# A change to a kernel

A Trainium2 kernel in raw Bass. Each change is traced through the code before it is run; then its result is given, and at the end why.

## The inputs

The reference program's inputs, by name, type and shape:

~~~text
dense_ctx: float32 [512, 16]
ids: int32 [512, 50]
tbl_0: float32 [1250, 300]
tbl_1: float32 [12500, 300]
tbl_2: float32 [1250, 300]
tbl_3: float32 [1250, 300]
tbl_4: float32 [1000, 300]
tbl_5: float32 [1000, 300]
tbl_6: float32 [1250, 300]
tbl_7: float32 [12500, 300]
tbl_8: float32 [12500, 300]
tbl_9: float32 [1250, 300]
tbl_10: float32 [1000, 300]
tbl_11: float32 [1250, 300]
tbl_12: float32 [12500, 300]
tbl_13: float32 [1000, 300]
tbl_14: float32 [1250, 300]
tbl_15: float32 [1250, 300]
tbl_16: float32 [1250, 300]
tbl_17: float32 [1250, 300]
tbl_18: float32 [1250, 300]
tbl_19: float32 [12500, 300]
tbl_20: float32 [1000, 300]
tbl_21: float32 [1000, 300]
tbl_22: float32 [1250, 300]
tbl_23: float32 [1250, 300]
tbl_24: float32 [1000, 300]
tbl_25: float32 [1000, 300]
tbl_26: float32 [1250, 300]
tbl_27: float32 [12500, 300]
tbl_28: float32 [1250, 300]
tbl_29: float32 [1000, 300]
tbl_30: float32 [1000, 300]
tbl_31: float32 [1000, 300]
tbl_32: float32 [1000, 300]
tbl_33: float32 [1000, 300]
tbl_34: float32 [1250, 300]
tbl_35: float32 [1000, 300]
tbl_36: float32 [1000, 300]
tbl_37: float32 [1250, 300]
tbl_38: float32 [1000, 300]
tbl_39: float32 [1250, 300]
tbl_40: float32 [1000, 300]
tbl_41: float32 [1000, 300]
tbl_42: float32 [1000, 300]
tbl_43: float32 [1250, 300]
tbl_44: float32 [1250, 300]
tbl_45: float32 [1250, 300]
tbl_46: float32 [1000, 300]
tbl_47: float32 [1000, 300]
tbl_48: float32 [1000, 300]
tbl_49: float32 [1000, 300]
r_label_embedding: float32 [512, 200, 300]
W_top1: float32 [216, 512]
b_top1: float32 [512]
W_top2: float32 [512, 256]
b_top2: float32 [256]
W_top3: float32 [256, 1]
L0_rec_w1: float32 [300, 8]
L0_rec_b1: float32 [8]
L0_rec_w2: float32 [8, 1]
L0_rec_w3: float32 [300, 8]
L0_rec_b3: float32 [8]
L0_rec_w4: float32 [8, 1]
L0_rec_w5: float32 [600, 300]
L0_rec_b5: float32 [300]
L0_rec_w6: float32 [300, 300]
L0_rec_b6: float32 [300]
L0_rec_w7: float32 [44850, 300]
L0_rec_b7: float32 [300]
L0_rec_w8: float32 [600, 300]
L0_rec_b8: float32 [300]
L0_rec_v: float32 [300, 4]
~~~

## The kernel

This version passes the check below. Lines that stand in the diff are not repeated here, as marked.

~~~python
from contextlib import ExitStack
import numpy as np
import concourse.bass as bass
from concourse import mybir
F32 = mybir.dt.float32
F32R = mybir.dt.float32r
I32 = mybir.dt.int32
ALU = mybir.AluOpType
ACT = mybir.ActivationFunctionType
AX = mybir.AxisListType
P = 128
B, F, E, K = 512, 50, 300, 200
T = 8
C = 4
BT = B // P
EC, ECH = 3, E // 3
CTX, H1, H2 = 16, 512, 256
KZ = K // 2
# ... lines 19 to 46 stand in the diff
            return ctx.enter_context(nc.sbuf_tensor(name, shape, dt))
        def pb(name, shape):
            return ctx.enter_context(nc.psum_tensor(name, shape, F32))
        def sem(name):
            return ctx.enter_context(nc.semaphore(name))
        stream = sb("stream", [P, GR, GF * E])
        vi, vj = (stream[:, FG, n * ROUNDS * TR * C:(n + 1) * ROUNDS * TR * C]
                  .rearrange("p (n c) -> p n c", c=C) for n in range(2))
        raw = sb("raw", [P, 2, TH * E])
# ... lines 56 to 72 stand in the diff
        junk = flat[:, part(JR * E)].rearrange("p (r e) -> p r e", r=JR)
        w5 = flat[0:ECH, part(2 * EC * E)].rearrange("p (c e) -> p c e", c=2 * EC)
        w6 = flat[0:ECH, part(EC * E)].rearrange("p (c e) -> p c e", c=EC)
        taken[0] = 0
        wt1 = flat[0:KZ, part(2 * H1)].rearrange("p (c n) -> p c n", c=2)
        wt1c = flat[0:CTX, part(H1)]
        ctxT = flat[0:CTX, part(B)]
        wt2 = flat[:, part(4 * H2)].rearrange("p (c n) -> p c n", c=4)
        wt3, bt1, bt2 = flat[:, part(2)], flat[:, part(4)], flat[:, part(2)]
        f7s = flat[:, part(E)]
        f7T = flat[0:ECH, part(EC * P)].rearrange("p (c b) -> p c b", c=EC)
        zT = flat[0:KZ, part(2 * P)].rearrange("p (c b) -> p c b", c=2)
# ... lines 85 to 101 stand in the diff
        pr = sb("pr", [P, 2, 2, F])
        absum = sb("absum", [P, F])
        padded = sb("padded", [P, F], I32)
        padrow = sb("padrow", [P, F])
        nmax = sb("nmax", [P, 2])
        psum_ = sb("psum_", [P, 2])
# ... lines 108 to 114 stand in the diff
        s_v = sem("v_loaded")
        s_wa = sem("w5_w6_w8_loaded")
        s_top = sem("top_weights_loaded")
        s_gat = [sem(f"gathered_{n}") for n in range(GR)]
        s_raw = [sem(f"w7_loaded_{s}") for s in range(2)]
        s_wh = sem("w7_high_ready")
        s_wl = sem("w7_low_ready")
        s_lab = [sem(f"labels_loaded_{s}") for s in range(LR)]
        s_ident = sem("ident_ready")
        s_wsp = sem("score_weights_summed")
        s_wsc = sem("score_weights_ready")
        s_g = sem("g_ready")
        s_gp = sem("g_product_ready")
        s_jf = sem("junk_free")
        s_ajf = sem("act_junk_free")
        s_df = sem("diag_free")
        s_sc = sem("scores_ready")
        s_e1 = sem("score_exp_ready")
        s_ab = sem("abs_ready")
        s_ms = sem("mask_steps")
        s_mx = sem("max_ready")
        s_p = sem("softmax_exp_ready")
        s_rd = sem("rden_ready")
        s_d = [sem("diag1_ready"), sem("diag2_ready")]
# ... lines 139 to 149 stand in the diff
        s_o8t = sem("o8_taken")
        s_lu = sem("labels_used")
        s_z = sem("z_ready")
        s_zt = sem("z_taken")
# ... lines 154 to 168 stand in the diff
            sp.dma_start(wsw, a["w13"]).then_inc(s_pre, 16)
            sp.dma_start(vi, a["vi"]).then_inc(s_v, 16)
            sp.dma_start(vj, a["vj"]).then_inc(s_v, 16)
            sp.dma_start(w5, a["w5"].rearrange("(c p) e -> p c e", p=ECH)).then_inc(s_wa, 16)
            sp.dma_start(w6, a["w6"].rearrange("(c p) e -> p c e", p=ECH)).then_inc(s_wa, 16)
            sp.dma_start(w8[:, :, :], a["w8"].rearrange("(c p) e -> p c e", p=ECH)).then_inc(s_wa, 16)
# ... lines 175 to 191 stand in the diff
            sp.dma_start(wt2, a["wt2"].rearrange("(c p) n -> p c n", p=P)).then_inc(s_top, 16)
            sp.dma_start(wt3, a["wt3"]).then_inc(s_top, 16)
            sp.dma_start(bt1, a["bt1"]).then_inc(s_top, 16)
            sp.dma_start(bt2, a["bt2"]).then_inc(s_top, 16)
            with sp.Fori(1, CHUNKS // LR) as r:
                for s in range(LR):
                    sp.wait_ge(s_lu, LR * (r - 1) + s + 1)
                    sp.dma_start(stream[:, s, :], a["lab"][bass.ds(LR * r + s, 1), :, :].rearrange("c p n -> (c p) n"))\
                      .then_inc(s_lab[s], 16)
# ... lines 201 to 207 stand in the diff
            pool.wait_ge(s_ident, 2)
            pool.affine_select(out=ident[:, :], in_=ident[:, :], compare_op=ALU.not_equal, fill=1.0, base=0,
                               pattern=[[-1, P]], channel_multiplier=1).then_inc(s_ident, 1)
            pool.wait_ge(s_ids, 16)
            for t in range(BT):
                for f in range(F):
                    slot, _ = group(t, f // GF)
                    if f % GF == 0:
                        n = FG * t + f // GF
                        if n == FG:
                            pool.wait_ge(s_g, 1)
                        if n >= GR:
                            pool.wait_ge(s_df, GF * (n - GR + 1) + DR)
                    at = f % GF * E
                    pool.indirect_dma_start(stream[:, slot, at:at + E], None, a[f"tbl_{f}"],
                                            bass.IndirectOffsetOnAxis(ids[:, t, f:f + 1], 0)).then_inc(s_gat[slot], 16)
            with pool.Fori(0, ROUNDS) as r:
                for s in range(2):
# ... lines 226 to 232 stand in the diff
            dve.tensor_tensor(vi, vi, vj, ALU.mult).then_inc(s_gp, 1)
            dve.wait_ge(s_gp, 1)
            dve.tensor_reduce(g[:, :], vi, AX.X, ALU.add).then_inc(s_g, 1)
            dve.wait_ge(s_wsp, 1)
            for n in range(2):
                dve.tensor_copy(wsc[:, n, :], acc[:, n, 0:E + 1]).then_inc(s_wsc, 1)
            dve.wait_ge(s_wsc, 2)
            def score(t, grp, i, j):
                slot, _ = group(t, grp)
                f = DR * i + j
                for s in range(2):
                    dve.wait_ge(s_jf, scored(t) + 2 * (GF * grp + f) + s + 1)
                    dve.scalar_tensor_tensor(junk[:, s, :], stream[:, slot, bass.ds(f * E, E)], 1.0,
                                             wsc[:, s, 0:E], ALU.mult, ALU.mult,
                                             accum_out=sa[:, s, bass.ds(GF * grp + f, 1)]).then_inc(s_jf, 1)
            def softmax(t):
                dve.wait_ge(s_ab, t + 1)
                dve.tensor_scalar(padded[:, :], absum[:, :], 0.0, None, ALU.is_equal).then_inc(s_ms, 1)
                dve.wait_ge(s_ms, 4 * t + 1)
                dve.wait_ge(s_e1, 2 * (t + 1))
                for s in range(2):
                    dve.copy_predicated(es[:, s, :], padded[:, :], padrow[:, :]).then_inc(s_ms, 1)
                dve.wait_ge(s_ms, 4 * t + 3)
                dve.tensor_reduce(nmax[:, :], es[:, :, :], AX.X, ALU.max).then_inc(s_ms, 1)
                dve.wait_ge(s_ms, 4 * t + 4)
                dve.tensor_scalar(nmax[:, :], nmax[:, :], -1.0, None, ALU.mult).then_inc(s_mx, 1)
                dve.wait_ge(s_p, 2 * (t + 1))
                dve.reciprocal(rden[:, t % 2, :], psum_[:, :]).then_inc(s_rd, 1)
            for t in range(-1, BT):
                for grp in range(FG):
                    if t + 1 < BT:
                        slot, count = group(t + 1, grp)
                        dve.wait_ge(s_gat[slot], count)
                    if t < 0:
                        with dve.Fori(0, 2) as i:
                            for j in range(DR):
                                score(0, grp, i, j)
                        continue
                    if t == 0:
                        dve.wait_ge(s_ident, 3)
                    with dve.Fori(0, 2) as i:
                        for j in range(DR):
                            f = GF * grp + DR * i + j
                            dve.wait_ge(s_df, F * t + f + 1)
                            dve.tensor_scalar(diag[:, j, 0, :], ident[:, :], pr[:, t % 2, 0, bass.ds(f, 1)], None,
                                              ALU.mult).then_inc(s_d[0], 1)
                            if t + 1 < BT:
# ... lines 280 to 307 stand in the diff
                        t = 2 * h + c // LC
                        dve.wait_ge(s_o8, t + 1)
                        dve.wait_ge(s_zt, t + 1)
                        dve.tensor_tensor(o8[:, :], po8[:, 0:E], o6[:, bass.ds(t, 1), :].rearrange("p t e -> p (t e)"),
                                          ALU.add).then_inc(s_o8t, 1)
                        dve.wait_ge(s_o8t, t + 1)
                    dve.wait_ge(s_lab[c % LR], 16 * (2 * LC // LR * h + c // LR + 1))
                    for k in range(LK):
                        sl = stream[:, c % LR, k * E:(k + 1) * E]
                        col = c % LC * LK + k
# ... lines 318 to 324 stand in the diff
                slot, _ = group(t, grp)
                f = DR * i + j
                act.wait_ge(s_ajf, F * t + GF * grp + f + 1)
                act.activation(ajunk, stream[:, slot, bass.ds(f * E, E)], ACT.Abs,
                               accum_out=absum[:, bass.ds(GF * grp + f, 1)]).then_inc(s_ajf, 1)
            def softmax(t):
                act.wait_ge(s_ajf, F * (t + 1) + 1)
                act.nop().then_inc(s_ab, 1)
                act.wait_ge(s_jf, scored(t + 1) + JR)
                for s in range(2):
                    act.activation(es[:, s, :], sa[:, s, :], ACT.Exp, bias=wsc[:, s, E:E + 1]).then_inc(s_e1, 1)
                act.wait_ge(s_mx, t + 1)
                for s in range(2):
                    act.activation(pr[:, t % 2, s, :], es[:, s, :], ACT.Exp, bias=nmax[:, s:s + 1],
                                   accum_out=psum_[:, s:s + 1]).then_inc(s_p, 1)
                act.wait_ge(s_p, 2 * (t + 1))
            def chunks(ap):
                return ap.rearrange("p (c b) -> p c b", b=P)
            def tail(t, n):
                if n:
                    act.wait_ge(s_tp, (STEPS - 1) * t + n)
                if n == 0:
                    act.wait_ge(s_pool, t + 1)
                    act.wait_ge(s_rd, t + 1)
                    for s in range(2):
# ... lines 350 to 360 stand in the diff
                    ins = act.activation(f6s, xp[:, 1, 0:E], ACT.Copy)
                elif n == 5:
                    ins = act.activation(f6T, chunks(xp[0:ECH, 0, 0:EC * P]), ACT.Copy)
                elif n == 6:
                    ins = act.activation(o6[:, t, :], xp[:, 2, 0:E], ACT.Copy)
                ins.then_inc(s_te, 1)
            for t in range(-1, BT):
                if t >= 1:
                    tail(t - 1, 0)
                for grp in range(FG):
                    if t + 1 < BT:
                        slot, count = group(t + 1, grp)
                        act.wait_ge(s_gat[slot], count)
                        if t >= 0:
                            act.wait_ge(s_ms, 4 * (t + 1))
                    with act.Fori(0, 2) as i:
                        for j in range(DR):
                            f = GF * grp + DR * i + j
                            if t >= 0:
                                act.wait_ge(s_df, F * t + f + 1)
                                act.wait_ge(s_ident, 3)
                                act.activation(diag[:, j, 1, :], ident[:, :], ACT.Copy,
                                               scale=pr[:, t % 2, 1, bass.ds(f, 1)]).then_inc(s_d[1], 1)
                            if t + 1 < BT:
                                absum_of(t + 1, grp, i, j)
                    if t >= 1:
                        tail(t - 1, grp + 1)
                if t >= 1:
                    tail(t - 1, FG + 1)
                if t + 1 < BT:
                    softmax(t + 1)
            for n in range(STEPS):
# ... lines 393 to 428 stand in the diff
                act.activation(f7T, chunks(xp[0:ECH, 0, 0:EC * P]), ACT.Copy).then_inc(s_che, 1)
            def tower(t):
                act.wait_ge(s_ml, 4 * t + 1)
                act.activation(zT, chunks(xp[0:KZ, 0, 0:2 * P]), ACT.Copy).then_inc(s_mle, 1)
                act.wait_ge(s_top, 16 * 7)
                act.wait_ge(s_ml, 4 * t + 2)
                for m in range(4):
                    ins = act.activation(h1T[:, m, :], xp[:, 1, m * P:(m + 1) * P], ACT.Relu, bias=bt1[:, m:m + 1])
                ins.then_inc(s_mle, 1)
                act.wait_ge(s_ml, 4 * t + 3)
                for m in range(2):
                    ins = act.activation(h2T[:, m, :], xp[:, 2, m * P:(m + 1) * P], ACT.Relu, bias=bt2[:, m:m + 1])
                ins.then_inc(s_mle, 1)
                act.wait_ge(s_ml, 4 * t + 4)
                act.activation(y_sb[:, bass.ds(t * P, P)], xp[0:1, 0, 0:P], ACT.Copy).then_inc(s_mle, 1)
            act.wait_ge(s_cf, TR * (ROUNDS - 1) + TLAST + CR)
            chain(0)
            with act.Fori(0, BT - 1) as t:
                act.wait_ge(s_o8, t + 1)
# ... lines 448 to 454 stand in the diff
                ins = pe.matmul(acc[:, n, 0:E + 1], w12[:, n, :], wsw[:, n, :], start=True, stop=True)
            ins.then_inc(s_wsp, 1)
            pe.wait_ge(s_ident, 3)
            pe.wait_ge(s_wa, 16 * 7)
            pe.wait_ge(s_wsc, 2)
            pe.nop().then_inc(s_df, DR)
            pe.nop().then_inc(s_cf, CR)
            pe.nop().then_inc(s_ajf, 1)
            pe.nop().then_inc(s_zt, 1)
            def weighted(t, grp, i, j, start, stop):
                slot, _ = group(t, grp)
                f = DR * i + j
                for s in range(2):
                    pe.wait_ge(s_d[s], F * t + GF * grp + f + 1)
                    ins = pe.matmul(acc[:, 2 * (t % 2) + s, 0:E], diag[:, j, s, :], stream[:, slot, bass.ds(f * E, E)],
                                    start=start, stop=stop, skip_group_check=True)
                ins.then_inc(s_df, 1)
            def tail(t, n):
                pe.wait_ge(s_te, STEPS * t + n)
                if n == 1:
                    for s in range(2):
                        for c in range(EC):
# ... lines 477 to 483 stand in the diff
                    bank, row, left, right = {2: (2, 0, qT, w5), 4: (1, 1, hT, w6), 6: (2, 3, f6T, w8)}[n]
                    count = 2 * EC if n == 2 else EC
                    pe.matmul(xp[:, bank, 0:E], ones[:, :], brow[:, row, :], start=True, stop=False)
                    for c in range(count):
                        ins = pe.matmul(xp[:, bank, 0:E], left[:, c, :], right[:, c, :], start=False,
                                        stop=c == count - 1)
                ins.then_inc(s_tp, 1)
            for t in range(BT):
                for grp in range(FG):
                    slot, count = group(t, grp)
                    pe.wait_ge(s_gat[slot], count)
                    if grp in (0, FG - 1):
                        for f in range(GF):
                            weighted(t, grp, f // DR, f % DR, grp == 0 and f == 0, grp > 0 and f == GF - 1)
                    else:
                        with pe.Fori(0, 2) as i:
                            for j in range(DR):
                                weighted(t, grp, i, j, False, False)
                    if t >= 1:
                        tail(t - 1, grp + 1)
                pe.wait_ge(s_df, F * (t + 1) + DR)
                pe.nop().then_inc(s_pool, 1)
                if t >= 1:
                    tail(t - 1, STEPS - 1)
            for n in range(1, STEPS):
                tail(BT - 1, n)
# ... lines 510 to 543 stand in the diff
                    ins = pe.transpose(xp[0:ECH, 0, c * P:(c + 1) * P], f7s[:, c * ECH:(c + 1) * ECH], ident[:, :])
                ins.then_inc(s_ch, 1)
                pe.wait_ge(s_che, 2 * t + 2)
                if not isinstance(t, int):
                    pe.wait_ge(s_o8t, t)
                for c in range(EC):
                    ins = pe.matmul(po8[:, 0:E], f7T[:, c, :], w8[:, EC + c, :], start=c == 0, stop=c == EC - 1)
                ins.then_inc(s_o8, 1)
            def tower(t):
                pe.wait_ge(s_lu, LC * (t + 1))
                for c in range(2):
                    ins = pe.transpose(xp[0:KZ, 0, c * P:(c + 1) * P], z[:, c * KZ:(c + 1) * KZ], ident[:, :])
                ins.then_inc(s_ml, 1)
                pe.wait_ge(s_ml, 4 * t + 1)
                pe.nop().then_inc(s_zt, 1)
                pe.wait_ge(s_mle, 4 * t + 1)
                pe.wait_ge(s_top, 16 * 7)
                for m in range(4):
                    ms = slice(m * P, (m + 1) * P)
                    for c in range(2):
                        pe.matmul(xp[:, 1, ms], wt1[:, c, ms], zT[:, c, :], start=c == 0, stop=False)
                    ins = pe.matmul(xp[:, 1, ms], wt1c[:, ms], ctxT[:, bass.ds(t * P, P)], start=False, stop=True)
                ins.then_inc(s_ml, 1)
                pe.wait_ge(s_mle, 4 * t + 2)
                for m in range(2):
                    for c in range(4):
                        ins = pe.matmul(xp[:, 2, m * P:(m + 1) * P], wt2[:, c, m * P:(m + 1) * P], h1T[:, c, :],
                                        start=c == 0, stop=c == 3)
                ins.then_inc(s_ml, 1)
                pe.wait_ge(s_mle, 4 * t + 3)
                for c in range(2):
                    ins = pe.matmul(xp[0:1, 0, 0:P], wt3[:, c:c + 1], h2T[:, c, :], start=c == 0, stop=c == 1)
                ins.then_inc(s_ml, 1)
                pe.wait_ge(s_mle, 4 * t + 4)
            chain(0)
            with pe.Fori(0, BT - 1) as t:
                chain(t + 1)
                tower(t)
            tower(BT - 1)
def layout(inputs):
# ... lines 584 to 592 stand in the diff
    d["w7"] = w7[halves].reshape(ROUNDS, 2, P, TH * E)
# ... lines 594 to 600 stand in the diff
    d["w24"] = np.stack([np.repeat(f[f"L0_rec_w{n}"], P, 1) for n in (2, 4)], 1)
    for n in (5, 6, 8):
        d[f"w{n}"] = f[f"L0_rec_w{n}"]
    for n in (5, 6, 7, 8):
        d[f"b{n}"] = f[f"L0_rec_b{n}"]
    d["lab"] = f["r_label_embedding"].reshape(BT, P, LC, LK * E).transpose(0, 2, 1, 3).reshape(BT * LC, P, LK * E)
    d["wt1"], d["wt2"] = f["W_top1"], f["W_top2"]
    d["wt3"] = np.ascontiguousarray(f["W_top3"].reshape(2, P).T)
    d["bt1"] = np.ascontiguousarray(f["b_top1"].reshape(4, P).T)
    d["bt2"] = np.ascontiguousarray(f["b_top2"].reshape(2, P).T)
    d["ctxT"] = np.ascontiguousarray(f["dense_ctx"].T)
    return {k: np.ascontiguousarray(x) for k, x in d.items()}
def kernel(**inputs):
    import concourse.bacc as bacc
    from concourse.bass_utils import run_bass_kernel_spmd
    nc = bacc.Bacc("TRN2", target_bir_lowering=False, num_devices=1)
    arrays = layout({k: np.asarray(v) for k, v in inputs.items()})
    aps = {k: nc.dram_tensor(f"in_{k}", v.shape, mybir.dt.from_np(v.dtype), kind="ExternalInput").ap()
           for k, v in arrays.items()}
    out = nc.dram_tensor("out_y", (B, 1), F32, kind="ExternalOutput").ap()
    build(nc, aps, out)
    r = run_bass_kernel_spmd(nc, [{f"in_{k}": v for k, v in arrays.items()}], core_ids=[0])
    return r.results[0]["out_y"]
~~~

## The check

Each version is built for the chip and then run in the instruction-level simulator with its race detector on. The run must end, and the outputs must be finite and agree with the reference within bounds. A version can fail by a data race, a semaphore race, a deadlock, NaN or inf, wrong values, a read of memory that it has not written, or a refusal by the build. The simulator fills memory that was never written with NaN and refuses most reads of bytes that still belong to an earlier tile.

## Change 1, to the kernel above

~~~diff
--- before.py
+++ after.py
@@ -19,28 +19,38 @@
 PAD = float(np.float32(-2 ** 32 + 1))
 PAIRS = E * (E - 1) // 2
 DG, TP = 5, 125
-TR = DG * E // TP
-ROUNDS = -(-PAIRS // (DG * E))
-LAST = PAIRS - (ROUNDS - 1) * DG * E
-TLAST = -(-LAST // TP)
-PLAST = LAST - (TLAST - 1) * TP
-HW = E + E // 2
+MIX = 2 * TP
+MR = (E - MIX) // 2
+TR = 2 + 2 * DG
+ROUNDS = E // 2 // DG
+TLAST = TR - 1
+HD = E + E // 2
+REP = HD - MIX
+assert MR * DG == TP and ROUNDS * DG * 2 == E
 TH = TR // 2
 GF = 10
 FG = F // GF
 GR = 8
 DR = 5
 JR = 2
-XB = 3
-CR = 3
+XB = 4
+CR = 4
 LK = 10
 LR = 8
 LC = K // LK
 assert TR % XB == 0 and TR % CR == 0 and (2 * LC) % LR == 0 and LK == GF and GF == 2 * DR and DR * 2 % JR == 0
+def block(k):
+    if k < 2:
+        return k, None
+    return (2, k - 2) if k < 2 + DG else (3, (k - 1 - DG) % DG)
 def pair_order():
-    q = np.arange(ROUNDS * DG * E)
-    i, d = q % E, q // E + 1
-    return i, (i + d) % E, q < PAIRS
+    p = np.arange(TP)
+    row = np.stack([MIX + MR * k + p // DG if k < 2 else TP * (block(k)[0] - 2) + p for k in range(TR)])
+    shift = np.stack([p % DG if k < 2 else 0 * p + block(k)[1] for k in range(TR)])
+    step = DG * (1 + np.arange(ROUNDS))[:, None, None]
+    i, j, n = (row + shift) + 0 * step, row + step, row + 0 * step
+    there = (step - shift < E // 2) | (n < TP) | (n >= E - (E // 2 - TP))
+    return i % E, j % E, there
 def build(nc, a, out):
     with ExitStack() as ctx:
         def sb(name, shape, dt=F32):
@@ -56,17 +66,17 @@
         w7h = sb("w7h", [P, 2, TH * E], F32R)
         w7l = sb("w7l", [P, 2, TH * E], F32R)
         q_sb = raw[:, 1, 0:2 * E].rearrange("p (a e) -> p a e", a=2)
-        f6s = q_sb[:, 0, :]
+        f6s, h_sb = q_sb[:, 0, :], q_sb[:, 1, :]
         qT = raw[0:ECH, 1, 2 * E:2 * E + 2 * EC * P].rearrange("p (c b) -> p c b", c=2 * EC)
         hT, f6T = qT[:, 0:EC, :], qT[:, EC:2 * EC, :]
         w12 = raw[0:T, 1, 0:2 * P].rearrange("p (a n) -> p a n", a=2)
         wsw = raw[0:T, 1, 2 * P:2 * P + 2 * (E + 1)].rearrange("p (a n) -> p a n", a=2)
-        cross = sb("cross", [P, BT, DG * E])
-        flat = cross[:, :, :].rearrange("p t n -> p (t n)")
+        first = sb("first", [P, TR, B])
+        flat = first[:, :, :].rearrange("p t n -> p (t n)")
         taken = [0]
         def part(n):
             taken[0] += n
-            assert taken[0] <= BT * DG * E
+            assert taken[0] <= TR * B
             return slice(taken[0] - n, taken[0])
         diag = flat[:, part(DR * 2 * P)].rearrange("p (r a n) -> p r a n", r=DR, a=2)
         wsc = flat[:, part(2 * (E + 1))].rearrange("p (a n) -> p a n", a=2)
@@ -85,17 +95,16 @@
         h1T = flat[:, part(4 * P)].rearrange("p (c b) -> p c b", c=4)
         h2T = flat[:, part(2 * P)].rearrange("p (c b) -> p c b", c=2)
         y_sb = flat[0:1, part(B)]
-        crossTh = sb("crossTh", [P, CR, B], F32R)
-        crossTl = sb("crossTl", [P, CR, B], F32R)
+        z, o8 = flat[:, part(K)], flat[:, part(E)]
+        second = sb("second", [P, 4, B])
+        crossh = sb("crossh", [P, CR, B], F32R)
+        crossl = sb("crossl", [P, CR, B], F32R)
         w8 = sb("w8", [ECH, 2 * EC, E])
-        hh = sb("hh", [P, BT, HW])
         o6 = sb("o6", [P, BT, E])
         g = sb("g", [P, ROUNDS * TR])
         ident = sb("ident", [P, P])
         brow = sb("brow", [1, 4, E])
         ones = sb("ones", [1, P])
-        z = sb("z", [P, K])
-        o8 = sb("o8", [P, E])
         ids = sb("ids", [P, BT, F], I32)
         sa = sb("sa", [P, 2, F])
         es = sb("es", [P, 2, F])
@@ -108,7 +117,7 @@
         rden = sb("rden", [P, 2, 2])
         acc = pb("acc", [P, BT, 512])
         xp = pb("xp", [P, XB, 512])
-        po8 = pb("po8", [P, 512])
+        po8 = xp[:, XB - 1, :]
         ajunk = po8[:, 0:E]
         s_ids = sem("ids_loaded")
         s_pre = sem("pool_weights_loaded")
@@ -139,11 +148,13 @@
         s_pool = sem("pools_summed")
         s_te = sem("tail_evacuated")
         s_tp = sem("tail_products")
+        s_hw = sem("h_written")
+        s_fi = sem("first_factors_loaded")
+        s_se = [sem(f"second_factors_loaded_{n}") for n in range(4)]
         s_cr = sem("cross_ready")
-        s_xt = sem("cross_transposed")
-        s_ch_ = sem("crossT_high_ready")
-        s_cl = sem("crossT_low_ready")
-        s_cf = sem("crossT_free")
+        s_crh = sem("cross_high_ready")
+        s_cl = sem("cross_low_ready")
+        s_cf = sem("cross_free")
         s_ch = sem("chain_products")
         s_che = sem("chain_evacuated")
         s_o8 = sem("o8_summed")
@@ -154,15 +165,19 @@
         s_ml = sem("tower_products")
         s_mle = sem("tower_evacuated")
         s_out = sem("out_written")
-        block = ctx.enter_context(nc.Block())
+        h_plain = nc.dram_tensor("h_plain", (HD, B), F32, kind="Internal").ap()
+        h_copies = nc.dram_tensor("h_copies", (REP, DG, B), F32, kind="Internal").ap()
+        engines = ctx.enter_context(nc.Block())
         def scored(t):
             return 2 * F * t
         def group(t, n):
             n = FG * t + n
             return n % GR, 16 * GF * (n // GR + 1)
+        HWRITES = 6
         STEPS = 7
         CHUNKS = BT * LC
-        @block.sync
+        AHEAD = 2
+        @engines.sync
         def _(sp):
             sp.dma_start(ids[:, :, :], a["ids"].rearrange("(t p) f -> p t f", p=P)).then_inc(s_ids, 16)
             sp.dma_start(w12, a["w24"]).then_inc(s_pre, 16)
@@ -175,17 +190,65 @@
             for n, name in enumerate(("b5", "b6", "b7", "b8")):
                 sp.dma_start(brow[0:1, n, :], a[name].rearrange("(o e) -> o e", o=1)).then_inc(s_wa, 16)
             sp.dma_start(raw[:, 0, :], a["w7"][0, 0]).then_inc(s_raw[0], 16)
-            sp.wait_ge(s_pool, BT)
-            for s in range(LR):
-                sp.dma_start(stream[:, s, :], a["lab"][s]).then_inc(s_lab[s], 16)
+            def copies(ap):
+                return ap.unsqueeze(1).broadcast_to([ap.shape[0], DG, ap.shape[1]])
+            for t in range(BT):
+                bs = slice(t * P, (t + 1) * P)
+                sp.wait_ge(s_te, STEPS * t + 4)
+                sp.dma_start(h_plain[0:E, bs].rearrange("(c p) b -> p c b", p=ECH), hT).then_inc(s_hw, 16)
+                sp.dma_start(h_plain[E:E + ECH, bs], hT[:, 0, :]).then_inc(s_hw, 16)
+                sp.dma_start(h_plain[E + ECH:HD, bs], hT[0:HD - E - ECH, 1, :]).then_inc(s_hw, 16)
+                at = E - MIX
+                sp.dma_start(h_copies[0:at, :, bs], copies(hT[ECH - at:ECH, 2, :])).then_inc(s_hw, 16)
+                sp.dma_start(h_copies[at:at + ECH, :, bs], copies(hT[:, 0, :])).then_inc(s_hw, 16)
+                sp.dma_start(h_copies[at + ECH:REP, :, bs], copies(hT[0:REP - at - ECH, 1, :])).then_inc(s_hw, 16)
+            def second_factors(r, n):
+                if n < 2:
+                    src = h_copies[bass.ds(DG * r + DG + MR * n, MR), :, :].rearrange("r a b -> (r a) b")
+                else:
+                    src = h_plain[bass.ds(DG * r + DG + TP * (n - 2), TP), :]
+                sp.dma_start(second[0:TP, n, :], src).then_inc(s_se[n], 16)
+            def first_factors(k):
+                n, shift = block(k)
+                if k < 2:
+                    src = bass.AP(h_plain.tensor, (MIX + MR * k) * B, [[B, MR], [B, DG], [1, B]])
+                else:
+                    src = h_plain[TP * (n - 2) + shift:TP * (n - 1) + shift, :]
+                sp.dma_start(first[0:TP, k, :], src).then_inc(s_fi, 16)
+            sp.wait_ge(s_hw, 16 * HWRITES * BT)
+            sp.wait_ge(s_tp, (STEPS - 1) * (BT - 1) + 4)
+            for n, k in ((0, 0), (1, 1), (2, 2)):
+                second_factors(0, n)
+                first_factors(k)
             sp.wait_ge(s_te, STEPS * BT)
             sp.dma_start(raw[:, 1, :], a["w7"][0, 1]).then_inc(s_raw[1], 16)
-            with sp.Fori(1, ROUNDS) as r:
-                for s in range(2):
-                    sp.wait_ge(s_wl, 2 * r + s - 1)
-                    sp.dma_start(raw[:, s, :], a["w7"][bass.ds(r, 1), s, :, :].rearrange("r p n -> (r p) n"))\
-                      .then_inc(s_raw[s], 16)
-            sp.wait_ge(s_xt, TR * (ROUNDS - 1) + TLAST)
+            for k in range(3, TR):
+                first_factors(k)
+                if k == DG:
+                    second_factors(0, 3)
+            def w7_half(r, s):
+                sp.wait_ge(s_wl, 2 * r + s - 1)
+                src = a["w7"][r, s] if isinstance(r, int) else a["w7"][bass.ds(r, 1), s, :, :].rearrange("r p n -> (r p) n")
+                sp.dma_start(raw[:, s, :], src).then_inc(s_raw[s], 16)
+            def round_loads(r, more):
+                sp.wait_ge(s_cr, TR * (r - 1) + 2)
+                second_factors(r, 0)
+                second_factors(r, 1)
+                w7_half(r, 1)
+                sp.wait_ge(s_cr, TR * (r - 1) + 2 + DG)
+                second_factors(r, 2)
+                if more:
+                    w7_half(r + 1, 0)
+                sp.wait_ge(s_cr, TR * r)
+                second_factors(r, 3)
+            w7_half(1, 0)
+            for r in range(1, LR + 1):
+                round_loads(r, True)
+                sp.dma_start(stream[:, r - 1, :], a["lab"][r - 1]).then_inc(s_lab[r - 1], 16)
+            with sp.Fori(LR + 1, ROUNDS - 1) as r:
+                round_loads(r, True)
+            round_loads(ROUNDS - 1, False)
+            sp.wait_ge(s_cr, TR * (ROUNDS - 1) + TLAST)
             sp.dma_start(wt1, a["wt1"][0:K, :].rearrange("(c p) n -> p c n", p=KZ)).then_inc(s_top, 16)
             sp.dma_start(wt1c, a["wt1"][K:K + CTX, :]).then_inc(s_top, 16)
             sp.dma_start(ctxT, a["ctxT"]).then_inc(s_top, 16)
@@ -201,7 +264,7 @@
             sp.wait_ge(s_mle, 4 * BT)
             sp.dma_start(out.rearrange("b o -> o b"), y_sb).then_inc(s_out, 16)
             sp.wait_ge(s_out, 16)
-        @block.gpsimd
+        @engines.gpsimd
         def _(pool):
             pool.memset(ident[:, :], 0.0).then_inc(s_ident, 1)
             pool.memset(ones[:, :], 1.0).then_inc(s_ident, 1)
@@ -226,7 +289,7 @@
                     pool.wait_ge(s_wh, 2 * r + s + 1)
                     pool.tensor_tensor(w7l[:, s, :], raw[:, s, :], w7h[:, s, :].bitcast(F32), ALU.subtract)\
                         .then_inc(s_wl, 1)
-        @block.vector
+        @engines.vector
         def _(dve):
             dve.memset(padrow[:, :], PAD).then_inc(s_jf, JR)
             dve.wait_ge(s_v, 32)
@@ -280,28 +343,35 @@
                                 score(t + 1, grp, i, j)
                 if t + 1 < BT:
                     softmax(t + 1)
-            def product(r, d):
-                dve.tensor_tensor(cross[:, :, d * E:(d + 1) * E], hh[:, :, 0:E],
-                                  hh[:, :, bass.ds(DG * r + d + 1, E)], ALU.mult).then_inc(s_cr, 1)
-            def low(r, k, rows):
+            def cross(r, k):
+                n, place = TR * r + k, block(k)[0]
+                if isinstance(r, int) and r == 0:
+                    dve.wait_ge(s_fi, 16 * (k + 1))
+                if k in (0, 1, 2, 2 + DG):
+                    dve.wait_ge(s_se[place], 16 * (r + 1))
+                if not (isinstance(r, int) and r == 0 and k < XB):
+                    dve.wait_ge(s_cl, n - XB + 1)
+                dve.scalar_tensor_tensor(xp[0:TP, k % XB, :], first[0:TP, k, :], g[0:TP, bass.ds(n, 1)],
+                                         second[0:TP, place, :], ALU.mult, ALU.mult).then_inc(s_cr, 1)
+            def low(r, k):
                 n = TR * r + k
-                dve.wait_ge(s_ch_, n + 1)
-                dve.scalar_tensor_tensor(crossTl[0:rows, k % CR, :], xp[0:rows, k % XB, :], g[0:rows, bass.ds(n, 1)],
-                                         crossTh[0:rows, k % CR, :].bitcast(F32), ALU.mult, ALU.subtract)\
-                   .then_inc(s_cl, 1)
-            def round_(r, tiles, rows_last, more):
-                for k in range(tiles):
-                    low(r, k, TP if k + 1 < tiles else rows_last)
-                    for d in range(DG):
-                        if more and k == min((E * (d + 1) - 1) // TP, TR - 1):
-                            dve.wait_ge(s_xt, TR * r + k + 1)
-                            product(r + 1, d)
-            dve.wait_ge(s_tp, (STEPS - 1) * (BT - 1) + 4)
-            for d in range(DG):
-                product(0, d)
-            with dve.Fori(0, ROUNDS - 1) as r:
-                round_(r, TR, TP, True)
-            round_(ROUNDS - 1, TLAST, PLAST, False)
+                dve.wait_ge(s_crh, n + 1)
+                dve.tensor_tensor(crossl[0:TP, k % CR, :], xp[0:TP, k % XB, :], crossh[0:TP, k % CR, :].bitcast(F32),
+                                  ALU.subtract).then_inc(s_cl, 1)
+            dve.wait_ge(s_te, STEPS * BT)
+            for k in range(TR):
+                cross(0, k)
+                if k >= AHEAD:
+                    low(0, k - AHEAD)
+            with dve.Fori(1, ROUNDS - 1) as r:
+                for k in range(TR):
+                    cross(r, k)
+                    low(r if k >= AHEAD else r - 1, (k - AHEAD) % TR)
+            for k in range(TLAST):
+                cross(ROUNDS - 1, k)
+                low(ROUNDS - 1 if k >= AHEAD else ROUNDS - 2, (k - AHEAD) % TR)
+            for k in range(TLAST - AHEAD, TLAST):
+                low(ROUNDS - 1, k)
             with dve.Fori(0, BT // 2) as h:
                 for c in range(2 * LC):
                     if c % LC == 0:
@@ -318,7 +388,7 @@
                         ins = dve.tensor_tensor_reduce(sl, sl, o8[:, :], 1.0, 0.0, ALU.mult, ALU.add,
                                                        z[:, col:col + 1])
                     ins.then_inc(s_lu, 1)
-        @block.scalar
+        @engines.scalar
         def _(act):
             act.wait_ge(s_wsc, 2)
             def absum_of(t, grp, i, j):
@@ -350,11 +420,12 @@
                         ins = act.activation(q_sb[:, s, :], acc[:, 2 * (t % 2) + s, 0:E], ACT.Copy,
                                              scale=rden[:, t % 2, s:s + 1])
                 elif n == 1:
+                    if t:
+                        act.wait_ge(s_hw, 16 * HWRITES * t)
                     for s in range(2):
                         ins = act.activation(qT[:, EC * s:EC * (s + 1), :], chunks(xp[0:ECH, s, 0:EC * P]), ACT.Copy)
                 elif n == 2:
-                    act.activation(hh[:, t, 0:E], xp[:, 2, 0:E], ACT.Copy)
-                    ins = act.activation(hh[:, t, E:HW], xp[:, 2, 0:HW - E], ACT.Copy)
+                    ins = act.activation(h_sb, xp[:, 2, 0:E], ACT.Copy)
                 elif n == 3:
                     ins = act.activation(hT, chunks(xp[0:ECH, 0, 0:EC * P]), ACT.Copy)
                 elif n == 4:
@@ -393,36 +464,27 @@
                 tail(BT - 1, n)
             def high(r, s):
                 act.wait_ge(s_raw[s], 16 * (r + 1))
-                if not isinstance(r, int):
+                if not (isinstance(r, int) and r == 0):
                     act.wait_ge(s_cf, TR * r + TH * (s - 1) + CR)
                 act.activation(w7h[:, s, :], raw[:, s, :], ACT.Copy).then_inc(s_wh, 1)
-            def evacuate(r, k, rows):
+            def cross_high(r, k):
                 n = TR * r + k
-                act.wait_ge(s_xt, n + 1)
+                act.wait_ge(s_cr, n + 1)
                 act.wait_ge(s_cf, n + 1)
-                act.activation(crossTh[0:rows, k % CR, :], xp[0:rows, k % XB, :], ACT.Copy,
-                               scale=g[0:rows, bass.ds(n, 1)]).then_inc(s_ch_, 1)
-            def round_(r, tiles, rows_last, more):
+                act.activation(crossh[0:TP, k % CR, :], xp[0:TP, k % XB, :], ACT.Copy).then_inc(s_crh, 1)
+            def round_(r, tiles, more):
                 for k in range(tiles):
-                    evacuate(r, k, TP if k + 1 < tiles else rows_last)
+                    cross_high(r, k)
                     if k == 2 and not (isinstance(r, int) and r == 0):
                         high(r, 1)
                     if k == 8 and more:
                         high(r + 1, 0)
-            act.wait_ge(s_g, 1)
             high(0, 0)
             high(0, 1)
-            round_(0, TR, TP, False)
-            act.wait_ge(s_raw[0], 32)
-            act.wait_ge(s_cf, TR - TH + CR)
-            act.activation(w7h[:, 0, :], raw[:, 0, :], ACT.Copy).then_inc(s_wh, 1)
+            round_(0, TR, True)
             with act.Fori(1, ROUNDS - 1) as r:
-                round_(r, TR, TP, True)
-            act.wait_ge(s_raw[1], 16 * ROUNDS)
-            act.wait_ge(s_cf, TR * (ROUNDS - 1) + CR)
-            act.activation(w7h[:, 1, :], raw[:, 1, :], ACT.Copy).then_inc(s_wh, 1)
-            for k in range(TLAST):
-                evacuate(ROUNDS - 1, k, TP if k + 1 < TLAST else PLAST)
+                round_(r, TR, True)
+            round_(ROUNDS - 1, TLAST, False)
             def chain(t):
                 act.activation(f7s, acc[:, bass.ds(t, 1), 0:E].rearrange("p t e -> p (t e)"), ACT.Copy).then_inc(s_che, 1)
                 act.wait_ge(s_ch, t + 1)
@@ -448,7 +510,7 @@
                 chain(t + 1)
                 tower(t)
             tower(BT - 1)
-        @block.tensor
+        @engines.tensor
         def _(pe):
             pe.wait_ge(s_pre, 32)
             for n in range(2):
@@ -477,7 +539,7 @@
                             ins = pe.transpose(xp[0:ECH, s, c * P:(c + 1) * P], q_sb[:, s, c * ECH:(c + 1) * ECH],
                                                ident[:, :])
                 elif n in (3, 5):
-                    src = hh[:, t, :] if n == 3 else f6s
+                    src = h_sb if n == 3 else f6s
                     for c in range(EC):
                         ins = pe.transpose(xp[0:ECH, 0, c * P:(c + 1) * P], src[:, c * ECH:(c + 1) * ECH], ident[:, :])
                 else:
@@ -510,34 +572,22 @@
             pe.wait_ge(s_te, STEPS * BT)
             for t in range(BT):
                 pe.matmul(acc[:, t, 0:E], ones[:, :], brow[:, 2, :], start=True, stop=False, skip_group_check=True)
-            def transpose(r, k, rows):
-                hi = (TP * k + rows - 1) // E
-                if k == 0 or hi > (TP * k - 1) // E:
-                    pe.wait_ge(s_cr, DG * r + hi + 1)
-                for t in range(BT):
-                    ins = pe.transpose(xp[0:rows, k % XB, t * P:(t + 1) * P], cross[:, t, TP * k:TP * k + rows], ident[:, :])
-                ins.then_inc(s_xt, 1)
-            def multiply(r, k, rows, last=False):
+            def multiply(r, k, last=False):
                 if k % TH == 0:
                     pe.wait_ge(s_wl, 2 * r + k // TH + 1)
                 pe.wait_ge(s_cl, TR * r + k + 1)
                 s, cols = k // TH, slice(k % TH * E, (k % TH + 1) * E)
                 for t in range(BT):
                     bs = slice(t * P, (t + 1) * P)
-                    for left, right in ((crossTh, w7h), (crossTh, w7l), (crossTl, w7h)):
-                        ins = pe.matmul(acc[:, t, 0:E], left[0:rows, k % CR, bs], right[0:rows, s, cols],
-                                        start=False, stop=last and left is crossTl, skip_group_check=True)
+                    for left, right in ((crossh, w7h), (crossh, w7l), (crossl, w7h)):
+                        ins = pe.matmul(acc[:, t, 0:E], left[0:TP, k % CR, bs], right[0:TP, s, cols],
+                                        start=False, stop=last and left is crossl, skip_group_check=True)
                 ins.then_inc(s_cf, 1)
-            transpose(0, 0, TP)
-            transpose(0, 1, TP)
             with pe.Fori(0, ROUNDS - 1) as r:
                 for k in range(TR):
-                    transpose(r + (k + 2) // TR, (k + 2) % TR, TP)
-                    multiply(r, k, TP)
+                    multiply(r, k)
             for k in range(TLAST):
-                if k + 2 < TLAST:
-                    transpose(ROUNDS - 1, k + 2, TP if k + 3 < TLAST else PLAST)
-                multiply(ROUNDS - 1, k, TP if k + 1 < TLAST else PLAST, last=k + 1 == TLAST)
+                multiply(ROUNDS - 1, k, last=k + 1 == TLAST)
             def chain(t):
                 pe.wait_ge(s_che, 2 * t + 1)
                 for c in range(EC):
@@ -584,9 +634,8 @@
     f = {k: np.ascontiguousarray(v) for k, v in inputs.items()}
     i, j, there = pair_order()
     lo, hi = np.minimum(i, j), np.maximum(i, j)
-    row = np.where(there, lo * (2 * E - 1 - lo) // 2 + hi - lo - 1, PAIRS)
     grid = np.full((ROUNDS, TR, P), PAIRS)
-    grid[:, :, 0:TP] = row.reshape(ROUNDS, TR, TP)
+    grid[:, :, 0:TP] = np.where(there, lo * (2 * E - 1 - lo) // 2 + hi - lo - 1, PAIRS)
     w7 = np.concatenate([f["L0_rec_w7"], np.zeros((1, E), np.float32)])
     d = {f"tbl_{n}": f[f"tbl_{n}"] for n in range(F)}
     halves = grid.reshape(ROUNDS, 2, TH, P).transpose(0, 1, 3, 2)
@@ -594,7 +643,7 @@
     v = np.concatenate([f["L0_rec_v"], np.zeros((1, C), np.float32)])
     for name, n in (("vi", i), ("vj", j)):
         at = np.full((ROUNDS, TR, P), E)
-        at[:, :, 0:TP] = np.where(there, n, E).reshape(ROUNDS, TR, TP)
+        at[:, :, 0:TP] = np.where(there, n, E)
         d[name] = np.ascontiguousarray(v[at.reshape(ROUNDS * TR, P).T])
     d["ids"] = f["ids"]
     d["w13"] = np.stack([np.concatenate([f[f"L0_rec_w{n}"].T, f[f"L0_rec_b{n}"][:, None]], 1) for n in (1, 3)], 1)
~~~

### Trace

1. The hunks in order.
- Constants: TR = 12, ROUNDS = 30, TLAST = 11, MIX = 250, MR = 25, HD = 450, REP = 200, XB = CR = 4; `block` is new and `pair_order` has a new body.
- SBUF: `cross`, `crossTh/l`, `hh`, `z`, `o8` go; `first` [128,12,512], `second`, `crossh/l` come; `z`, `o8` become parts of `flat`, `h_sb` of `raw[:,1]`.
- PSUM: `po8` becomes bank 3 of `xp`, so `ajunk` lies there too.
- Semaphores: `s_hw`, `s_fi`, `s_se[4]`, `s_crh` are new. DRAM: `h_plain`, `h_copies`.
- Sync: h writes, factor loads, w7 and label loads. DVE: `cross` into `xp`, `low`. ACT: `cross_high`, tail changes. PE: the transposes go. Host: the grid.

2. Does the pair order cover each pair once? Block 0 has rows 250+p//5 and shift p%5; block 1 has rows 275..299. Blocks 2..6 have rows 0..124 with shifts 0..4. For k=7, (7-1-5)%5 = 1, then 2, 3, 4, and k=11 gives 10%5 = 0, rows 125..249. With step = 5(r+1), the pair is (row+shift, row+step), at distance step-shift, from 1 to 150. Each distance occurs once per shift. For a fixed shift, row runs over all 300 values. The distance 150 arises only at step 150, shift 0: r=29, k=2 and k=11, plus MIX rows with p%5 = 0. `there` at distance 150 keeps n<125 or n>=275. Residues mod 300 pair n with n+150: n in 0..124 covers 0..124 against 150..274, and n in 275..299 covers 125..149 against 275..299. That makes 150 pairs, each once. In the last round k=11 (shift 0, rows 125..249) has no wanted pair, so TLAST = 11 drops nothing.

3. Do the factors match? `first` k=0 reads h_plain at row (250+m)+shift, since `[[B, MR],[B, DG],[1,B]]` gives m+d in p = 5m+d order. The maximum row is 299+4 = 303 < 450, and h_plain[300:450] repeats h[0:150]. `second` for n<2 reads `h_copies[5r+5+25n ...]`, 25 rows, each five times. h_copies[x] must be h[(250+x)%300], as row+step = 250+25n+m+5(r+1). The writes: at = 50, copies(hT[50:100, 2]) are h[250..299]; then h[0..99]; then hT[0:50,1] = h[100..149]. Total 200, and the last read ends at 150+25+25 = 200, with 199 as its last index. For n = 2, 3 the row is 5r+5+125(n-2), up to 150+250 = 400. The values agree. The five-fold broadcast is in the source only, and destinations are named once.

4. Does `first` overlap its aliases while still in use? `flat` holds diag, wsc, junk, w5, w6 first; TR*B = 6144 floats, and k=0 covers columns 0..511. Diag is 5*2*128 = 1280 columns, so k = 0, 1, 2 (to 1535) cover diag and part of wsc (602, columns 1280..1881). Then junk 600 (1882..2481), w5 1800 (2482..4281), w6 900 (4282..5181). Early loads for k = 0..2 come after `s_tp >= 6*3+4`, the last tile's step-4 product on PE; every weighted matmul precedes it on PE in order, and diag reads precede too. The wsc columns up to 1535 are `wsc[:,0,0:256]`, read by DVE score and by ACT bias (column E=300 of s=0 is 1580, beyond; s=1 later). DVE scores finished before `s_jf`, which ACT waited on for its softmax, which precedes pr and diag and so PE. Closed. k>=3 waits s_te STEPS*BT, after w5, w6 (PE's n=4) are read. 

5. The other parts after `taken[0] = 0`: wt1 1024, wt1c 512, ctxT 512, wt2 1024, wt3 2, bt1 4, bt2 2, f7s 300, f7T 384, zT 256, h1T 512, h2T 256, y 512: 5300. z 200 and o8 300 give 5800 <= 6144. The top loads wait s_cr >= 12*29+11 = 359, the last cross, so all reads of `first` are done. f7s is written by ACT after its s_cf wait, PE's count, which follows all crosses. z and o8 are written by DVE after its own crosses; dve.tensor_tensor o8 waits s_o8. z's first write follows s_o8t. Closed.

6. SBUF space: `cross` went (4*1500*4 = 24000 B), crossTh/l 3*512*4*2 = 12288, hh 4*450*4 = 7200, z and o8 2000: 45488 removed. Added: first 24576, second 8192, crossh/l 16384: 49152, growth 3664. But TH falls from 12/2: old TR = 1500/125 = 12, unchanged; old ROUNDS = ceil(44850/1500) = 30, so g, stream views are unchanged. PSUM: acc 4 + xp 4 = 8 banks, as before (4+3+1).
Total SBUF from the printed sizes: stream 8*3000*4 = 96000; raw, w7h, w7l each 2*6*300*4 = 14400, together 43200; first 24576; second 8192; crossh/l 16384; w8 7200; o6 4800; g 1440; ident 512; brow 4800; ones 512; ids 800; sa, es 800; pr 800; absum, padded, padrow 600; nmax, psum_, rden 32: 210648 B. About 208 KiB is usable, so it fits by about 2,200 B, small padding aside; lines 47 to 55 show only raw after stream and hide no other allocation except possibly helpers.

7. Bank 3 of xp: `ajunk` is written by ACT `absum_of` during t+1 <= 3, while cross k=3 comes after s_te 28. ACT order ends absum before it. Tail uses banks 0..2. po8 in chain: PE writes it after `chain` f7s, after the last subtract. Its last cross use is n = 355 (k=7 of round 29), and k=3..; PE has waited s_cl for 359. ACT's reads precede through s_crh. Closed. Tower uses banks 0, 1, 2 only.

8. DVE `cross`: PSUM output fp32, two SBUF tensors from partition 0 and a [P,1] scalar; legal. `low` has one PSUM input. Bank reuse: cross n waits s_cl >= n-3, thus low(n-4) done; low(n-4) had waited s_crh for ACT's read. DVE order: at trip k, low n-2 has been issued two after cross; before cross n, lows through n-3 are issued, so n-4 is available. No hang. Bank collision: cross n writes bank n%4, ACT reads n-1 or n-2, DVE reads n-2 low. ACT's read and DVE's low of one bank are ordered by s_crh. Fine. crossl slot reuse: low n writes slot n%4 after s_crh n+1, ACT having waited s_cf >= n+1; s_cf starts at CR = 4, so multiply n-4 +1 is done. Closed.

9. Does g[0:TP] stand initialised? g is 360 columns; vi reduces all 128 rows. s_g is incremented by DVE and cross on DVE no longer waits; a wait s_g once stood on ACT, gone. DVE issues g's reduce early, and many DVE waits lie between; the cross waits s_te >= 28, an ACT count. Chain: Pool waits `s_g, 1` before group 5's gather, s_gat, then ACT, then s_te: ordered transitively.

10. The h chain: does sync's `s_te >= 7t+4` guard hT? Tail n=3 writes hT as the fourth increment. ACT n=1 of t+1 waits s_hw 96(t+1) before rewriting qT, whose first half is hT. All six writes of tile t posted: 16*6 each. For t=3, n=1 waits 288, sync issues tile 2's writes after s_te 18: tail n=3 of tile 2, met. But f6T (n=5) writes qT[:, EC:], separate. PE at n=4 reads hT. Shared s_hw: all waits ask the full sum issued so far; sync cannot issue tile t+1 writes before s_te 7(t+1)+4, which follows ACT's wait. No mixing.
h_sb: `q_sb[:,1,:]` is written at n=2 while q_sb was read by PE at n=1. ACT waits s_tp 6t+2, covering the PE transposes. f6s at n=4 writes q_sb[:,0]. Next tile n=0 writes q_sb[:,1], after h_sb was read by PE at n=3, confirmed through s_tp 4. Closed.

11. raw[:,1] load waits s_te 28; f6T, hT reads by PE: hT by n=4, f6T by n=6, before te 7. The DRAM writes reading hT have `s_hw 16*6*4`. q_sb spans 600 columns, qT to 600+768 = 1368 <= 1800. Good.

12. Sync loads in rounds: `round_loads(r)` rewrites second 0,1 after s_cr 12(r-1)+2. k=0 reads place 0, k=1 place 1; count 2 covers both. Place 2 by k=2..6: 2+5 = 7 closes. Place 3 by k = 7..11: s_cr >= 12r. For cross(r, 7), DVE waits s_se[3] 16(r+1). The first loads: (0,0),(1,1),(2,2) and n=3 at k=5. `s_se` is awaited at exact full counts, one load in flight each. s_fi is different: `s_fi, 16*(k+1)` is waited while up to 12 loads run on one semaphore.

13. Is that a shared-semaphore race? Loads k=0,1,2 are all issued back to back on sync; k=3..11 too after s_te. DVE's `dve.wait_ge(s_fi, 16 * (k + 1))` with k=0 needs 16, while loads 1 and 2 can each contribute early +1s. DVE first waits s_te 28, but nothing waits for the first three loads; sync itself never waits for s_fi. The Trainium skill, on why a DMA increments by 16, says two DMAs in flight on one semaphore let a wait pass before the earlier has landed, with one semaphore per slot required. The factor partitions are 125, whose slowest dim 125 gives k = 5 engines (25 for block 0 and 1's DRAM side against 125: 5), so 11 increments come at once from each. With k=3 waiting for 64 while nine loads run, load 4's increments can fill for load 3. So a wait can be met by different increments.
Is the same pattern in the passing code? `s_wa, 16*7` and `s_top, 16*7` and `s_v, 32` wait for totals; `s_gat[slot]` waits 16*10 multiples, totals per slot with reuse held by s_df. `s_raw` and `s_lab` are per slot. Passing code nowhere waits on a partial count, so the new wait stands out.

14. Remaining: w7. `w7_half(r,s)` waits s_wl 2r+s-1: for (1,0), 1; for (1,1), 2. s_wl counts Pool's w7l, after s_wh, so raw is free. ACT high(r+1,0) at k=8 waits s_cf 12(r+1)-6+4 = 12r+10, so multiplies to 12r+5 done, when cross_high 12r+8 has been issued: PE needs only s_cl 12r+6. No hang. Sync: w7_half(r+1,0) waits s_wl 2r+1, w7l for half 0 of round r, from high(r,0) in round r-1. It sits after s_cr 12(r-1)+7; fine. w7_half(r,1) waits s_wl 2r, half 1 of r-1, high at k=2 of round r-1, which needs s_cf 12(r-1)+6-6... +4: small; fine. PE multiply k=6 needs s_wl 2r+2, loaded meanwhile. Labels into stream slots: after round 1, past the pools and vi/vj users. Good.

15. The weighing. Pair order, factors, space, bank reuse and the h round trip close. What does not close is `s_fi`: twelve loads, at first three and then nine in flight, with DVE waiting on intermediate multiples that increments of different loads can meet. A race checker on semaphores would meet it at cross(0, 0) or cross(0, 3); the stale read of `first` would follow from it as a data race. The forecast is a semaphore race.

Verdict before the run: it fails with a semaphore race (chance of passing: 14 in 100).

### Result

The version failed with a semaphore race.

~~~text
SemaphoreRace: DVE (I-5152) waits for semaphore $146 first_factors_loaded >= 16, which can be met by SP (I-96) (incremented it to 16) and also by SP (I-100) (incremented it to 48): on hardware the wait may pass after either.
~~~

## Trying a fix

Step 13 found this: DVE's wait for 16 is `cross(0, 0)`; SP I-96 is the load of `first[0:TP, 0, :]`, and I-100, reaching 48, likely that of k = 2. Each of the twelve loads needs its own semaphore, which also mends every later partial count.

~~~diff
--- before.py
+++ after.py
@@ -150,5 +150,5 @@
         s_tp = sem("tail_products")
         s_hw = sem("h_written")
-        s_fi = sem("first_factors_loaded")
+        s_fi = [sem(f"first_factors_loaded_{k}") for k in range(TR)]
         s_se = [sem(f"second_factors_loaded_{n}") for n in range(4)]
         s_cr = sem("cross_ready")
@@ -215,5 +215,5 @@
                 else:
                     src = h_plain[TP * (n - 2) + shift:TP * (n - 1) + shift, :]
-                sp.dma_start(first[0:TP, k, :], src).then_inc(s_fi, 16)
+                sp.dma_start(first[0:TP, k, :], src).then_inc(s_fi[k], 16)
             sp.wait_ge(s_hw, 16 * HWRITES * BT)
             sp.wait_ge(s_tp, (STEPS - 1) * (BT - 1) + 4)
@@ -347,5 +347,5 @@
                 n, place = TR * r + k, block(k)[0]
                 if isinstance(r, int) and r == 0:
-                    dve.wait_ge(s_fi, 16 * (k + 1))
+                    dve.wait_ge(s_fi[k], 16)
                 if k in (0, 1, 2, 2 + DG):
                     dve.wait_ge(s_se[place], 16 * (r + 1))
~~~

Each `s_fi[k]` gets one increment of 16, from the load its wait guards, so no other load can fill the count. Eleven more semaphores are taken; the printed ones stay far below 256. The `s_hw` and `s_se` waits ask for all that has been issued, and their next loads follow those waits. The left risk is a fault behind the first one, in the aliasing of `first` or in the pair values; the recount finds none. Chance of passing: 82 in 100.

The patched version passed the check.

The pass confirms the cause and shows that no other fault stops this version in the check; a chip run was not made. The patch cures the fault, gives up no overlap and adds no order, but takes eleven more semaphores. The try's "Each of the twelve loads needs its own semaphore" is too strong: loads may share one if every increment that a wait does not count is ordered after that wait or after the increments it counts, for example where the wait asks for the total issued so far and later loads follow it. The printed code shows no other place to mend.

## Why change 1 failed

The rule comes from the message and from the Trainium skill's page on DMA: with several DMAs in flight on one semaphore, a partial count does not say which has landed. Before the change no such wait existed: DVE made the products from `hh` in SBUF, ordered by compute semaphores, and the `w7` loads had one semaphore per slot.

A chip would be exposed too (not run). The destination has 125 partitions, so a load uses at most 5 engines and at least 11 increments arrive at once. Two unfinished loads give 22, past one step of 16, so `first` may be read with old bytes of its aliases, such as `diag` at k = 0.

The trace in hindsight. Step 13 decided it, for the right cause. Its 16 - 5 = 11 recounts correctly, and the message confirms cross(0, 0), the first place step 15 offered. Some statements are false, none touching the finding. Step 2: "k=11 gives 10%5 = 0"; `(k - 1 - DG) % DG` is 5 % 5, with the same result 0. Also in step 2, "Each distance occurs once per shift" is wrong: a distance fixes both step and shift, so it occurs at one shift only. Step 14: "high at k=2 of round r-1, which needs s_cf" fails for r = 1, where `high(0, 1)` is called before `round_(0, TR, True)`, with no `s_cf` wait. Step 13's "Passing code nowhere waits on a partial count" holds for the printed waits on DMA semaphores, which ask for totals. The pass of the patched version settles, for the simulator, the doubts on space, pair order and hangs. No independent second fault was named, and none showed.

To carry over. When a change puts several DMAs in flight on one semaphore, check that every wait asks for the total of all that can have been issued by then, or that each increment it does not count is ordered after the wait or after the increments it counts. Otherwise add that order, or give each separately awaited load or set of loads its own semaphore.
